# A change to a kernel

A Trainium2 kernel in raw Bass. Each change is traced through the code before it is run; then its result is given, and at the end why.

## The inputs

From the reference program:

~~~python
kernel_name = 'mk_hybrid_d1_jaxref_r4_1cff83'
~~~

The reference program's inputs, by name, type and shape:

~~~text
L0_attn_a_x: float32 [8, 1024, 256]
L0_attn_a_Wq: float32 [256, 256]
L0_attn_a_Wk: float32 [256, 256]
L0_attn_a_Wv: float32 [256, 256]
L0_attn_a_Wo: float32 [256, 256]
L0_attn_b_Wq: float32 [256, 256]
L0_attn_b_bq: float32 [256]
L0_attn_b_Wk: float32 [256, 256]
L0_attn_b_bk: float32 [256]
L0_attn_b_Wv: float32 [256, 256]
L0_attn_b_bv: float32 [256]
L0_attn_b_Wo: float32 [256, 256]
L0_attn_b_bo: float32 [256]
L0_ffn_wf: float32 [256, 256]
L0_ffn_uf: float32 [256, 256]
L0_ffn_bf: float32 [256]
L0_ffn_wi: float32 [256, 256]
L0_ffn_ui: float32 [256, 256]
L0_ffn_bi: float32 [256]
L0_ffn_wc: float32 [256, 256]
L0_ffn_uc: float32 [256, 256]
L0_ffn_bc: float32 [256]
L0_ffn_wo: float32 [256, 256]
L0_ffn_uo: float32 [256, 256]
L0_ffn_bo: float32 [256]
L0_ffn_in_c: float32 [256]
~~~

## The kernel

This version passes the check below. Parts that the changes do not touch are left out, as marked.

~~~python
from contextlib import ExitStack
import concourse.bass as bass
from concourse import mybir
F32 = mybir.dt.float32
BF16 = mybir.dt.bfloat16
I32 = mybir.dt.int32
ALU = mybir.AluOpType
ACT = mybir.ActivationFunctionType
AX = mybir.AxisListType
P = 128
B, T, D = 8, 1024, 256
H = 16
HD = D // H
NT = T // P
KT = D // P
CH = 512
HV = HD + 1
SLOT = 64
# ... lines 19 to 26 left out
MAX_UNITS = []
for i in range(NT - 1, NT // 2 - 1, -1):
    MAX_UNITS.append([(i, 0, 4, 0)])
# ... lines 30 to 35 stand in the diff
assert NU == len(EXP_UNITS)
HEADS = 4
GROUP = HEADS * NU
# ... lines 39 to 45 stand in the diff
GATES = ((WF, UF), (WI, UI), (WC, UC))
C_BQ, C_BK, C_BF, C_BI, C_BC, C_IN = (2 * n for n in range(6))
SPLIT = ((0, 0), (0, 1), (1, 0))
class Counts:
    def __init__(self):
        self.seen = {}
    def later(self, name, n=1):
        self.seen[name] = self.seen.get(name, 0) + n
        return name, self.seen[name]
    def at(self, end):
        return end[1]
    def next(self, name, n=1):
        return self.at(self.later(name, n))
# ... lines 59 to 69 left out
for phase in (1, 2):
# ... lines 71 to 76 left out
for phase in (1, 2):
# ... lines 78 to 83 left out
def norms_to(phase, which, b):
    return sum(1 for n in NORMS[:NORMS.index((phase, which, b)) + 1] if n[0] == phase)
def turned_before(phase, which, b):
    n = NORMS.index((phase, which, b))
    return KT * (TURNS.index(NORMS[n - 1]) + 1) if n else 0
def mixer_kernel(nc, x, weights, cols, rows, key_rows, masks, out):
    with ExitStack() as ctx:
# ... lines 91 to 94 left out
        sem = {}
        for name in (
            "const_in", "const_ready", "const_stored", "w_in0", "w_in1", "w_split",
            "g_act", "g_dve", "xt_act", "xt_dve", "xw_out", "xw_stored0", "xw_stored1",
            "gate", "gate_used", "state_high", "state_split", "cu", "act_step", "dve_step", "pool_step",
            "hx_in0", "hx_in1", "h_sum", "h_tanh", "h_added", "x2_out", "x2_biased",
            "sp_log", "phi_done", "q_split", "own_full", "own_taken", "kt_full", "kt_in", "sum_full", "sum_taken",
            "pv_done", "heads_ready", "heads_turned",
            "pk_low", "pk_sent0", "pk_sent1", "pk_sent2", "pk_sent3", "pk_in0", "pk_in1", "pk_in2",
            "mx_full", "mx_taken", "mx_ready", "mx_parts", "mx_turned", "mx_row", "mx_sent0", "mx_sent1",
            "ex_full", "ex_taken", "probs_used", "ot_ready", "ot_turned",
            "fin_in0", "fin_in1", "fin_sum", "fin_tanh", "fin_done", "fin_out0", "fin_out1",
        ):
            sem[name] = ctx.enter_context(nc.semaphore(name))
        for phase in (1, 2):
            for name in ("xa_full", "stat1_", "stat2_", "ln_norm", "ln_low", "pk_raw", "v_ready", "o_taken", "o_low",
# ... lines 111 to 117 left out
        W = [sb(f"w_{part}", [P, 12, KT, D], BF16) for part in ("high", "low")]
        XA = sb("x_for_attention", [P, NT, D], F32)
        XR = sb("x_residual", [P, NT, D], F32)
        XN = sb("ln", [P, NT, D], F32)
        XL = sb("ln_low", [P, NT, D], BF16)
        ON = sb("attention_out", [P, NT, D], F32)
        OL = sb("attention_out_low", [P, NT, D], BF16)
        XI = sb("ffn_h", [P, 2, 2 * D], F32)
        XW = sb("x_wo_out", [P, 2, 2 * D], F32)
        XT1 = [sb(f"ln1_turned_{part}", [P, KT, T], BF16) for part in ("high", "low")]
        XT2 = [sb(f"ln2_turned_{part}", [P, KT, T], BF16) for part in ("high", "low")]
        VB = sb("values", [P, NT, H * HV], F32)
        QK = sb("qk_block", [P, 2, T], F32)
        QKP = [sb(f"qk_{part}", [P, 2, T], BF16) for part in ("high", "low")]
# ... lines 132 to 140 left out
        CP = [sb(f"state_{part}", [P, KT, T], BF16) for part in ("high", "low")]
        TG = sb("gate_tanhs", [P, 3, CH], F32)
        CU = sb("state_part_of_h", [P, NT, D], F32)
        ST = sb("ln_stats", [P, NT, 6], F32)
# ... lines 145 to 148 left out
        COL = sb("feature_vectors", [P, 12], F32)
        ROW = sb("row_vectors", [P, 3, D], F32)
        ident = sb("identity", [P, P], BF16)
        ident32 = sb("identity_fp32", [P, P], F32)
        mask_t = sb("mask_turned", [P, P], BF16)
        mask_s = sb("mask_scores", [P, P], BF16)
# ... lines 155 to 158 left out
        V = [VB[:, :, :], MIX[:, 0:NT * H * HV].rearrange("p (n v) -> p n v", n=NT)]
        OT = MIX[:, NT * H * HV:NT * H * HV + CH]
# ... lines 161 to 169 left out
        KF = [by_head_block(QSF[:, 0:KT * T]), by_head_block(KSF[:, 0:KT * T])]
        KB = QSF[:, KT * T:KT * T + 2 * D].rearrange("p (a d) -> p a d", a=2)
        SF = KSF[:, KT * T:KT * T + 2 * KT * SW].rearrange("p (a k v) -> p a k v", a=2, k=KT)
        PT = PR[:, 8:12, :]
        U = XI[:, :, :].rearrange("p a b -> p (a b)")
        G = [ps(f"general_{n}", [P, CH], F32) for n in range(2)]
        SB = [ps(f"scores_{n}", [P, CH], F32) for n in range(2)]
        TB = [ps(f"turned_scores_{n}", [P, CH], F32) for n in range(2)]
        OB = [ps(f"out_of_heads_{n}", [P, CH], F32) for n in range(2)]
        STB = SB + TB
        XB = OB[1]
        LAST = NT - 1
        max_bank, turn_bank = {}, {}
        general_of = {"act": [], "dve": []}
        def tokens(t, b):
            return t[b].rearrange("(n p) d -> p n d", p=P)
        def pair(t, c):
            return t[:, 2 * c:2 * c + 2, :].rearrange("p n d -> p (n d)")
# ... lines 188 to 190 left out
            return columns.bitcast(BF16)[:, 1::2]
        def parts_of(r):
# ... lines 193 to 198 stand in the diff
            return LAST * (n // NT) + min(n % NT, LAST)
        def group_in(gg):
            return 0 <= gg < B * GROUPS
# ... lines 202 to 206 left out
        def _(sp):
# ... lines 208 to 223 left out
                    sp.wait_ge(sem["xw_out"], w.next("xw_out"))
# ... lines 225 to 230 left out
                sp.dma_start(XA[:, :, :], tokens(x, fb)).then_inc(sem["xa_full1"], 16)
# ... lines 232 to 234 left out
                    sp.wait_ge(sem[f"ln_norm{phase}"], 4 * norms_to(phase, "ln2", b - 1))
# ... lines 236 to 275 left out
            def store_qk(nb, r):
                sp.wait_ge(sem["pk_low"], 4 * nb + r + 1)
                store_block(nb % 2, r, parts_of(r), sem[f"pk_sent{r}"])
# ... lines 279 to 304 left out
            for b in range(-2, B + 1):
# ... lines 306 to 317 left out
                    load_h(b + 2, 3)
                if batch_in(b - 1):
# ... lines 320 to 328 stand in the diff
                    sp.wait_ge(sem["h_added"], 4 * (b + 3))
                    sp.dma_start(tokens(x2_dram, b + 2), XA[:, :, :]).then_inc(sem["x2_out"], 16)
# ... lines 331 to 336 stand in the diff
                sp.wait_ge(sem[f"xw_stored{n}"], 16 + 2 * 2 * 16 * B)
            sp.wait_ge(sem["x3_out2"], 16 * B)
            sp.wait_ge(sem["x2_out"], 16 * B)
            sp.wait_ge(sem["xt_dve"], KT * len(TURNS))
# ... lines 341 to 355 left out
        def _(pe):
# ... lines 357 to 359 left out
            def drain_general():
                for end in general.rest():
                    pe.wait_ge(sem[end[0]], w.at(end))
            def general_bank(consumer):
                end = general.turn(w.later(consumer))
                if end:
                    pe.wait_ge(sem[end[0]], w.at(end))
                place[0] += 1
                return G[(place[0] - 1) % 2]
            def turn_part(high, low, part, k, bank):
                for n in range(NT):
                    at = slice(k * P, (k + 1) * P)
                    src = low[:, n, at] if part else top(high[:, n, at])
                    mm = pe.transpose(bank[:, :].bitcast(BF16)[:, n * P:(n + 1) * P], src, ident[:, :])
                mm.then_inc(sem[("g_act", "g_dve")[k]], 1)
# ... lines 375 to 381 left out
            def by_token(bank, m, src, c, tiles=(0, 1)):
                for n in tiles:
                    t0 = (2 * c + n) * P
                    todo = [(k, xp, wp) for k in range(KT) for xp, wp in SPLIT]
                    for i, (k, xp, wp) in enumerate(todo):
                        mm = pe.matmul(bank[:, n * D:(n + 1) * D], src[xp][:, k, t0:t0 + P], W[wp][:, m, k, :],
                                       start=(i == 0), stop=(i == len(todo) - 1))
                return mm
            def gate_piece(unit, bank, first, last):
# ... lines 391 to 395 left out
                    pe.wait_ge(sem["state_split"], w.next("state_split"))
                for n in range(first, last):
                    m, k, wp, xp, src = todo[n]
                    mm = pe.matmul(bank[:, :], W[wp][:, m, k, e * P:(e + 1) * P], src[xp][:, k, c * CH:(c + 1) * CH],
                                   start=(n == 0), stop=(n == len(todo) - 1))
                if last == len(todo):
                    mm.then_inc(sem["g_act"], 1)
# ... lines 403 to 410 stand in the diff
                bank = general_bank(consumer)
                general_of[engine].append(bank)
# ... lines 413 to 482 left out
            def linear_attention(s):
# ... lines 484 to 489 left out
                    chunk_out(n)
                if j == 11 and chunk_in(n + 1) and (n + 1) % NT < LAST:
# ... lines 492 to 511 stand in the diff
                    gg, u, g = m // GROUP, m % GROUP // HEADS, (m % HEADS) ^ 1
                    r, at = 2 * (gg % 3) + g // 2, SLOT * (g % 2)
                    if m % GROUP == 0:
                        pe.wait_ge(sem[f"pk_in{gg % 3}"], 64 * (gg // 3 + 1))
                    end = scores.turn(w.later("mx_taken"))
                    if end:
                        pe.wait_ge(sem[end[0]], w.at(end))
                    bank_s = max_bank[m] = SB[place[2] % 2]
# ... lines 520 to 526 left out
                if 0 <= s < STEPS:
# ... lines 528 to 533 left out
                    bank_t = TB[s % 2]
                    mask_ex = has_mask(EXP_UNITS[ue], False)
                    for n, (j, i0, tiles, first) in enumerate(EXP_UNITS[ue]):
                        ex = pe.matmul(bank_t[:, first * P:(first + tiles) * P],
# ... lines 538 to 551 stand in the diff
                    pe.wait_ge(sem["v_ready2"], 4 * (gg // GROUPS + 1))
                if u in (0, 2) and gg:
                    pe.wait_ge(sem["o_taken2"], 2 * (gg - 1) + (1 if u == 0 else 2))
                pe.wait_ge(sem["ex_taken"], HEADS * (unit + 1))
# ... lines 556 to 568 left out
                pe.wait_ge(sem["mx_parts"], gg + 1)
# ... lines 570 to 575 left out
                             ).then_inc(sem["mx_turned"], 1)
# ... lines 577 to 582 left out
            def fill(phase, b, k):
# ... lines 584 to 588 left out
                            pe.wait_ge(sem[f"ln_low{phase}"], 4 * norms_to(phase, "ln1", nb))
# ... lines 590 to 600 left out
                                mm.then_inc(sem["g_act"], 1)
# ... lines 602 to 608 left out
                                mm.then_inc(sem["g_dve"], 1)
                if batch_in(pb):
# ... lines 611 to 623 left out
                            mm.then_inc(sem["g_dve"], 1)
# ... lines 625 to 627 left out
                            pe.wait_ge(sem[f"ln_low{phase}"], 4 * norms_to(phase, "ln2", pb))
# ... lines 629 to 637 left out
                            mm.then_inc(sem["g_act"], 1)
                    if 68 <= k < 140:
                        unit, piece = (k - 68) // 6, (k - 68) % 6
# ... lines 641 to 643 left out
            for s in STAGES:
                linear_attention(s)
# ... lines 646 to 666 stand in the diff
            w = Counts()
            def step(instruction):
                instruction.then_inc(sem["act_step"], 1)
                act.wait_ge(sem["act_step"], w.next("act_step"))
            def gate_tanh(unit, bank):
                group, g = unit // 3, unit % 3
                if group and g == 0:
                    act.wait_ge(sem["gate_used"], w.next("gate_used"))
                act.wait_ge(sem["g_act"], w.next("g_act"))
# ... lines 676 to 678 left out
                                     ).then_inc(sem["gate"], 1)
            def state_high():
                act.wait_ge(sem["gate_used"], w.next("gate_used"))
                nc.scalar.copy(flat(CP[0][:, :, :]), flat(CS[:, :, :])).then_inc(sem["state_high"], 1)
# ... lines 683 to 686 left out
            def general_in():
                act.wait_ge(sem["g_act"], w.next("g_act"))
                return general_of["act"].pop(0)[:, :]
# ... lines 690 to 718 left out
            def turned_in(dst, part):
                nc.scalar.copy(dst[part][:, 0, :], general_in().bitcast(BF16)).then_inc(sem["xt_act"], 1)
# ... lines 721 to 732 left out
                act.wait_ge(sem["mx_turned"], gg + 1)
# ... lines 734 to 736 left out
                               ).then_inc(sem["mx_row"], 1)
            def send_max(gg):
                act.wait_ge(sem["mx_row"], gg + 1)
                r = 2 * (gg % 3)
                for g in range(2):
                    for n in range(2):
                        at = 2 * NT * (2 * g + n)
                        act.dma_start(QS[SLOT * g + QROWS + n:SLOT * g + QROWS + n + 1, r:r + 2, :].rearrange(
                            "a r (b c) -> a (r b) c", c=P), MR[at:at + 2 * NT, gg % 2, :]
                            ).then_inc(sem[f"mx_sent{gg % 2}"], 16)
            def qk_in(nb, r, c):
# ... lines 748 to 760 stand in the diff
                    if phase == 1 and k == 6:
# ... lines 762 to 764 left out
                    for e, k0 in ((0, 7), (1, 31)):
                        if k in range(k0, k0 + 8, 2):
                            n = (k - k0) // 2
                            (raw_in if phase == 1 else qk_in)(nb, 2 * e + n // 2, n % 2)
# ... lines 769 to 778 stand in the diff
                    if k in (55, 57):
                        turned_in(XT2, (k - 55) // 2)
                    if k in (61, 63, 65, 67):
                        c = (k - 61) // 2
                        act.wait_ge(sem[f"xw_stored{c % 2}"], w.next(f"xw_stored{c % 2}", 16))
                        nc.scalar.copy(XW[:, c % 2, :], general_in()).then_inc(sem["xw_out"], 1)
# ... lines 785 to 795 left out
            for s in STAGES:
                b, k = s // BATCH, s % BATCH
                gg, kk = s // GROUP, s % GROUP
                if 0 <= s < STEPS:
                    exp_unit(s)
                if kk == 21 and group_in(gg):
# ... lines 802 to 812 stand in the diff
                nc.scalar.activation(a, a, ACT.Tanh).then_inc(sem["fin_tanh"], 1)
# ... lines 814 to 836 stand in the diff
                if n == 0:
# ... lines 838 to 852 left out
                else:
                    i = dve.scalar_tensor_tensor(out=rs, in0=NY[:, :], scalar=1.5, in1=rs, op0=ALU.add, op1=ALU.mult)
                    step(i)
# ... lines 856 to 862 stand in the diff
                    i.then_inc(sem["cu"], 1)
                dve.wait_ge(sem["cu"], w.next("cu", 4))
            dve.wait_ge(sem["const_in"], w.next("const_in", 64))
# ... lines 866 to 906 left out
                                  ).then_inc(sem["state_split"], 1)
# ... lines 908 to 910 left out
            def general_in():
                dve.wait_ge(sem["g_dve"], w.next("g_dve"))
                return general_of["dve"].pop(0)[:, :]
            def turned_in(dst, part):
                dve.tensor_copy(dst[part][:, 1, :], general_in().bitcast(BF16)).then_inc(sem["xt_dve"], 1)
# ... lines 916 to 941 left out
            def phi(nb, r):
                n = 4 * nb + r
                dve.wait_ge(sem["sp_log"], n + 1)
                if r % 2 and nb >= 2:
                    dve.wait_ge(sem["pv_done"], NT * (nb - 1))
                t = QK[:, r % 2, :]
                step(dve.tensor_scalar(t, t, 0.0, PHI_EPS, ALU.max, ALU.add))
                dve.tensor_tensor(KF[nb % 2][:, r // 2, :] if r % 2 else t, t, U, ALU.add).then_inc(sem["phi_done"], 1)
            def normalise(c):
                for t in (2 * c, 2 * c + 1):
                    i = dve.tensor_scalar(XN[:, t, :], XR[:, t, :], MV[:, 1, t, 0:1], RS[:, 1, t:t + 1],
                                          ALU.subtract, ALU.mult)
                i.then_inc(sem["ln_norm1"], 1)
            def plain_values_in(nb, c):
                if c == 0 and nb >= 2:
                    dve.wait_ge(sem["pv_done"], NT * (nb - 1))
                dve.tensor_copy(V[nb % 2][:, 2 * c:2 * c + 2, :].rearrange("p n (h v) -> p n h v", v=HV)[:, :, :, 0:HD],
                                general_in().rearrange("p (n h v) -> p n h v", n=2, v=HD)
                                ).then_inc(sem["v_ready1"], 1)
# ... lines 961 to 963 left out
                    dve.wait_ge(sem["mx_parts"], gg - 1)
                dve.wait_ge(sem["mx_full"], m + 1)
# ... lines 966 to 969 left out
                r.then_inc(sem["mx_taken"], 1)
            def combine(gg):
                dve.wait_ge(sem["mx_taken"], GROUP * (gg + 1))
                m = MP[:, gg % 2]
                dve.tensor_tensor(m[:, :, NT // 2:NT], m[:, :, NT // 2:NT], m[:, :, NT + NT // 2:2 * NT], ALU.max
                                  ).then_inc(sem["mx_ready"], 1)
# ... lines 976 to 984 left out
                    ).then_inc(sem["o_taken2"], 1)
            def values_in(nb, c):
                if c == 0 and nb >= 2:
                    dve.wait_ge(sem["probs_used"], NU * GROUPS * (nb - 1))
                dst = V[nb % 2][:, 2 * c:2 * c + 2, :].rearrange("p n (h v) -> p n h v", v=HV)
                bank = general_in()
                for n in range(2):
# ... lines 992 to 1041 stand in the diff
                            step(i)
                    if 70 <= k < 77:
# ... lines 1044 to 1050 stand in the diff
                if j in (1, 3, 5, 7) and chunk_in(n):
                    own_mask(n, j // 2)
                if j == 8 and chunk_in(n) and n % NT < LAST:
# ... lines 1054 to 1060 stand in the diff
            set_state()
            for s in STAGES:
                b, k = s // BATCH, s % BATCH
# ... lines 1064 to 1076 stand in the diff
                    dve.wait_ge(sem[f"fin_in{b % 2}"], w.next(f"fin_in{b % 2}", 32))
                    a = flat((XN, ON)[b % 2][:, :, :])
                    dve.tensor_tensor(a, a, flat(CU[:, :, :]), ALU.add).then_inc(sem["fin_sum"], 1)
                if b >= 1:
                    dve.wait_ge(sem["fin_tanh"], w.next("fin_tanh"))
# ... lines 1082 to 1085 left out
        def _(pool):
            w = Counts()
            def state_low():
                pool.wait_ge(sem["state_high"], w.next("state_high"))
                pool.tensor_tensor(flat(CP[1][:, :, :]), flat(CS[:, :, :]), flat(CP[0][:, :, :]), ALU.subtract
                                   ).then_inc(sem["state_split"], 1)
            pool.wait_ge(sem["const_ready"], w.next("const_ready"))
            pool.wait_ge(sem["const_stored"], w.next("const_stored", 96))
            def sum_h(fb, c):
                if fb == 0:
                    pool.wait_ge(sem["cu"], c + 1)
                pool.wait_ge(sem[f"hx_in{c % 2}"], 16 * (2 * fb + c // 2 + 1))
                pool.tensor_tensor(XI[:, c % 2, :], XI[:, c % 2, :], pair(CU, c), ALU.add).then_inc(sem["h_sum"], 1)
            def add_h(fb, c):
                if c == 0:
                    pool.wait_ge(sem["xa_full2"], 16 * (fb + 1))
                pool.wait_ge(sem["h_tanh"], 4 * fb + c + 1)
                pool.tensor_tensor(pair(XA, c), pair(XA, c), XI[:, c % 2, :], ALU.add).then_inc(sem["h_added"], 1)
            def out_low(bb, k):
                pool.wait_ge(sem["o_taken2"], 2 * (GROUPS * bb + 2 * k + 2))
                pool.tensor_tensor(OL[:, :, k * P:(k + 1) * P], ON[:, :, k * P:(k + 1) * P], upper_of(ON, k),
                                   ALU.subtract).then_inc(sem["o_low2"], 1)
# ... lines 1108 to 1112 left out
            def split_q(nb, e):
                pool.wait_ge(sem["phi_done"], 4 * nb + 2 * e + 1)
                if nb >= 2:
                    pool.wait_ge(sem["pv_done"], NT * (nb - 1))
                for odd in range(2):
# ... lines 1118 to 1125 stand in the diff
                if gg:
                    pool.wait_ge(sem["mx_turned"], gg)
# ... lines 1128 to 1131 left out
                i.then_inc(sem["pool_step"], 1)
                pool.wait_ge(sem["pool_step"], w.next("pool_step"))
                for s in range(2):
                    i = pool.tensor_tensor(parts[:, s, 1], m[:, s], parts[:, s, 0], ALU.subtract)
                i.then_inc(sem["mx_parts"], 1)
            def normalise(phase, which, src, c):
                for t in (2 * c, 2 * c + 1):
                    i = pool.tensor_scalar(XN[:, t, :], src[:, t, :], MV[:, which, t, 0:1], RS[:, which, t:t + 1],
                                           ALU.subtract, ALU.mult)
                i.then_inc(sem[f"ln_norm{phase}"], 1)
            def layer_norm(phase, which, src, b):
                done = 4 * (norms_to(phase, f"ln{which}", b) - 1)
                if (phase, which) != (1, 2):
                    pool.wait_ge(sem[f"stat{which}_{phase}"], b + 1)
                    if turned_before(phase, f"ln{which}", b):
                        pool.wait_ge(sem["xt_dve"], turned_before(phase, f"ln{which}", b))
                for c in range(4):
                    if (phase, which) != (1, 2):
                        normalise(phase, which - 1, src, c)
                        if c:
                            ln_low(phase, done, c - 1)
                    elif c:
                        ln_low(phase, done, c - 1)
                ln_low(phase, done, 3)
# ... lines 1156 to 1175 left out
            for b in range(-2, B + 1):
# ... lines 1177 to 1187 left out
                if batch_in(nb):
                    qk_low(nb, 1)
# ... lines 1190 to 1207 stand in the diff
                    out_low(b, 0)
                if group_in(GROUPS * b + 3):
# ... lines 1210 to 1234 left out
    row = [a[n] for n in ("L0_attn_b_bv", "L0_attn_b_bo", "L0_ffn_bo")]
    slope = np.float32(2.0 ** (-8.0 / H)) ** np.arange(1, H + 1, dtype=np.float32)
    bias = slope[:, None] * (np.arange(T, dtype=np.float32) - T // 2)
# ... lines 1238 to 1241 left out
        bias = bias - top
# ... lines 1243 to 1265 left out
~~~

## The check

Each version is built for the chip and then run in the instruction-level simulator with its race detector on. The run must end, and the outputs must be finite and agree with the reference within bounds. A version can fail by a data race, a semaphore race, a deadlock, NaN or inf, wrong values, a read of memory that it has not written, or a refusal by the build. The simulator fills memory that was never written with NaN and refuses most reads of bytes that still belong to an earlier tile. The race detector takes semaphore waits and drains, with what follows from them, as order. Queue order serves between TensorE's matmuls and transposes, except in the row-tile case below; on another engine it does not order a compute instruction's write after an earlier compute instruction's read, whatever the distance. It also counts as data races, when nothing orders them, two engines on one PSUM bank and 32-partition quadrant, reads included; two matmuls from different row tiles of one tiling mode into one bank and quadrant; and two Pool instructions in which different Q7 cores both read or both write the same 16 partitions, the cores being counted from each operand's start partition. A wait on an engine's compute instruction covers its earlier compute instructions. Most reads of SBUF or PSUM bytes last written under another tensor's name are refused, padding included.

## Change 1, to the kernel above

~~~diff
--- before.py
+++ after.py
@@ -30,6 +30,7 @@
     rest, other = i - 3, NT - 1 - i
     MAX_UNITS.append([(i, 4, rest, 0)] + ([(other - 1, 0, other, rest)] if other else []))
 MAX_UNITS.append([(3, 0, 4, 0)])
+MAX_UNITS = [MAX_UNITS[n] for n in (0, 1, 3, 5, 7, 2, 8, 4, 6)]
 EXP_UNITS = [[(0, 0, 4, 0)], [(1, 1, 3, 0), (3, 3, 1, 3)], [(0, 4, 4, 0)], [(2, 2, 2, 0), (6, 6, 2, 2)]]
 EXP_UNITS += [[(j, 4, 4, 0)] for j in range(1, 5)] + [[(5, 5, 3, 0), (7, 7, 1, 3)]]
 NU = len(MAX_UNITS)
@@ -39,7 +40,8 @@
 GROUPS = H // HEADS
 BATCH = GROUPS * GROUP
 STEPS = B * BATCH
-LEAD = GROUP + 8
+LEAD = GROUP + 12
+HALF_ROWS = 64
 TAIL = 9
 Q_, K_, V_, O_, WF, UF, WI, UI, WC, UC, WO, UO = range(12)
 HALF = (UF, UI, UC, UO)
@@ -193,6 +195,8 @@
             return [t[:, r % 2, :] for t in QKP]
         def batch_in(b):
             return 0 <= b < B
+        def gate_place(unit):
+            return XW[:, 0, :] if unit in (3, 9) else TG[:, unit % 3, :]
         def chunk_in(n):
             return 0 <= n < B * NT
         def sums_to(n):
@@ -320,9 +324,6 @@
                     store_residual(2, b - 1)
                 if batch_in(b):
                     load_group(GROUPS * b + 3)
-                if batch_in(b + 1):
-                    store_qk(b + 1, 2)
-                    store_qk(b + 1, 3)
                 if batch_in(b):
                     load_residual(2, b)
                 if batch_in(b + 2):
@@ -331,6 +332,8 @@
                 if batch_in(b - 1):
                     store_xw(b - 1)
                 if batch_in(b + 1):
+                    store_qk(b + 1, 2)
+                    store_qk(b + 1, 3)
                     load_group(GROUPS * (b + 1))
                     load_group(GROUPS * (b + 1) + 1)
             for n in range(2):
@@ -403,8 +406,11 @@
             def state_part():
                 pe.wait_ge(sem["state_split"], w.next("state_split"))
                 for c in range(4):
-                    by_token(general_bank("cu"), UO, CP, c).then_inc(sem["g_dve"], 1)
-                drain_general()
+                    if c >= 2:
+                        pe.wait_ge(sem["cu"], w.next("cu"))
+                    by_token(G[c % 2], UO, CP, c).then_inc(sem["g_dve"], 1)
+                for c in range(2):
+                    pe.wait_ge(sem["cu"], w.next("cu"))
             pe.wait_ge(sem["const_ready"], w.next("const_ready"))
             pe.wait_ge(sem["w_split"], w.next("w_split", 6))
             def general_for(engine, consumer):
@@ -492,20 +498,23 @@
                     keys_turned(n + 1)
                 if j == 14 and chunk_in(n):
                     chunk_turned(n)
-            def masked(bank, pieces, mask, at_end):
+            def masked(bank, pieces, mask, at_end, rows_=slice(0, P), stop=True):
                 blocks = [first + tiles - 1 if at_end else first
                           for i, k0, tiles, first in pieces if (k0 + tiles == i + 1 if at_end else i == k0)]
                 if len(blocks) == 2:
                     step = blocks[1] - blocks[0]
                     pe_out = bank[:, :].rearrange("p (a b) -> p a b", b=P)[:, blocks[0]:blocks[1] + 1:step, :]
-                    m = mask[:, :].rearrange("p (a b) -> p a b", a=1).broadcast_to([P, 2, P])
+                    m = mask[rows_, :].rearrange("p (a b) -> p a b", a=1).broadcast_to([rows_.stop - rows_.start, 2, P])
                 else:
                     pe_out = bank[:, blocks[0] * P:(blocks[0] + 1) * P]
-                    m = mask[:, :]
-                return pe.matmul(pe_out, ident[:, :], m, start=False, stop=True)
+                    m = mask[rows_, :]
+                return pe.matmul(pe_out, ident[rows_, :], m, start=False, stop=stop)
             def has_mask(pieces, at_end):
                 return any(k0 + tiles == i + 1 if at_end else i == k0 for i, k0, tiles, first in pieces)
-            def attend(s):
+            def attend(s, b, k):
+                pre, post = fill_slots(b, k)
+                for n in pre:
+                    fill_slot(s, b, k, n)
                 m = s + LEAD
                 mx = mask_max = ex = mask_ex = None
                 if 0 <= m < STEPS:
@@ -538,14 +547,30 @@
                                        KS[at:at + KROWS, r, j * P:(j + 1) * P],
                                        QS[at:at + KROWS, r, i0 * P:(i0 + tiles) * P],
                                        start=(n == 0), stop=not mask_ex)
-                if mask_max:
-                    mx = masked(bank_s, MAX_UNITS[u], mask_s, True)
+                halves = [slice(HALF_ROWS * n, HALF_ROWS * (n + 1)) for n in range(2)]
+                if (mask_max or mask_ex) and len(post) and 0 <= s < STEPS:
+                    own_row, other = s % 2, 1 - s % 2
+                    if mask_max:
+                        masked(bank_s, MAX_UNITS[u], mask_s, True, halves[other], False)
+                    if mask_ex:
+                        masked(bank_t, EXP_UNITS[ue], mask_t, False, halves[own_row], False)
+                    fill_slot(s, b, k, post[0])
+                    post = post[1:]
+                    if mask_max:
+                        mx = masked(bank_s, MAX_UNITS[u], mask_s, True, halves[own_row])
+                    if mask_ex:
+                        ex = masked(bank_t, EXP_UNITS[ue], mask_t, False, halves[other])
+                else:
+                    if mask_max:
+                        mx = masked(bank_s, MAX_UNITS[u], mask_s, True)
+                    if mask_ex:
+                        ex = masked(bank_t, EXP_UNITS[ue], mask_t, False)
                 if mx is not None:
                     mx.then_inc(sem["mx_full"], 1)
-                if mask_ex:
-                    ex = masked(bank_t, EXP_UNITS[ue], mask_t, False)
                 if ex is not None:
                     ex.then_inc(sem["ex_full"], 1)
+                for n in post:
+                    fill_slot(s, b, k, n)
             def values_unit(unit):
                 gg, u = unit // NU, unit % NU
                 if gg % GROUPS == 0 and u == 0:
@@ -646,21 +671,114 @@
                 fill(1, s // BATCH, s % BATCH)
             drain_general()
             state_part()
+            last_use = [None, None]
+            def take_bank(n, consumer):
+                if last_use[n]:
+                    pe.wait_ge(sem[last_use[n][0]], w.at(last_use[n]))
+                last_use[n] = w.later(consumer)
+                return G[n]
+            def turn_both(high, low, part):
+                for k in range(KT):
+                    turn_part(high, low, part, k, take_bank(k, ("xt_act", "xt_dve")[k]))
+                    general_of[("act", "dve")[k]].append(G[k])
+            def feature_half(bank, m, src, e, c, n, rows_, start, stop):
+                k, (wp, xp) = n // 3, SPLIT[n % 3]
+                return pe.matmul(bank[:, :], W[wp][rows_, m, k, e * P:(e + 1) * P],
+                                 src[xp][rows_, k, c * CH:(c + 1) * CH], start=start, stop=stop)
+            def gate_half(bank, unit, n, rows_, start, stop):
+                group, g = unit // 3, unit % 3
+                m, src = ((GATES[g][0], XT2), (GATES[g][1], CP))[n // 6]
+                return feature_half(bank, m, src, group % 2, group // 2, n % 6, rows_, start, stop)
+            def token_half(bank, m, src, c, n, rows_, start, stop):
+                tile, k, (xp, wp) = n // 6, n % 6 // 3, SPLIT[n % 3]
+                t0 = (2 * c + tile) * P
+                return pe.matmul(bank[:, tile * D:(tile + 1) * D], src[xp][rows_, k, t0:t0 + P],
+                                 W[wp][rows_, m, k, :], start=start, stop=stop)
+            def fill_kind(b, k):
+                u, j = k // HEADS, k % HEADS
+                if j < 3:
+                    if batch_in(b + 1):
+                        if u in (1, 2):
+                            return "qk", (0, u - 1), 4 * j, 4, 2 if j == 1 else 0
+                        if 6 <= u < 10:
+                            return "v", (u - 6) // 2, 12 * ((u - 6) % 2) + 4 * j, 4, 0
+                        if 10 <= u < 14:
+                            return "qk", (1, (u - 10) // 2), 6 * ((u - 10) % 2) + 2 * j, 2, 0
+                    if batch_in(b - 1):
+                        if u in (4, 5):
+                            return "o", u - 4, 8 * j, 8, 4 if j == 1 else 0
+                        if u in (15, 16):
+                            return "xw", u - 15, 8 * j, 8, 4 if j == 1 else 0
+                        if 17 <= u < 35:
+                            at = 3 * ((u - 17) % 3) + j
+                            if at < 8:
+                                return "gate", (u - 17) // 3, 3 * at, 3, 0
+                return None, None, 0, 0, 0
+            def fill_slots(b, k):
+                kind, pair_, first, count, pre = fill_kind(b, k)
+                return range(first, first + pre), range(first + pre, first + count)
+            def fill_slot(s, b, k, n):
+                kind, p, first, count, pre = fill_kind(b, k)
+                todo = 6 if kind == "qk" else 12
+                consumer = {"qk": "pk_raw2", "v": "v_ready2", "o": "x3_done2", "xw": "xw_out", "gate": "gate"}[kind]
+                engine = "dve" if kind in ("v", "o") else "act"
+                if n == 0:
+                    for bank in range(2):
+                        take_bank(bank, consumer)
+                    if kind == "gate" and p == 0:
+                        pe.wait_ge(sem["state_split"], w.next("state_split"))
+                whole = not 0 <= s < STEPS
+                if whole and n >= todo:
+                    return
+                last = n == (todo if whole else 2 * todo) - 1
+                for bank in range(2):
+                    half = (bank + n // todo) % 2
+                    rows_ = slice(0, P) if whole else slice(HALF_ROWS * half, HALF_ROWS * (half + 1))
+                    start, i = n == 0, n % todo
+                    if kind == "qk":
+                        mm = feature_half(G[bank], (Q_, K_)[p[1]], XT1, p[0], bank, i, rows_, start, last)
+                    elif kind == "gate":
+                        mm = gate_half(G[bank], 2 * p + bank, i, rows_, start, last)
+                    elif kind == "v":
+                        mm = token_half(G[bank], V_, XT1, 2 * p + bank, i, rows_, start, last)
+                    elif kind == "o":
+                        mm = token_half(G[bank], O_, XT2, 2 * p + bank, i, rows_, start, last)
+                    else:
+                        mm = token_half(G[bank], WO, XT2, 2 * p + bank, i, rows_, start, last)
+                    if last:
+                        mm.then_inc(sem["g_act" if engine == "act" else "g_dve"], 1)
+                        general_of[engine].append(G[bank])
+            def turns(b, k):
+                if batch_in(b + 1) and k in (0, 2):
+                    if k == 0:
+                        pe.wait_ge(sem["ln_low2"], 4 * norms_to(2, "ln1", b + 1))
+                    turn_both(XN, XL, k // 2)
+                if batch_in(b - 1) and k in (12, 14):
+                    if k == 12:
+                        pe.wait_ge(sem["o_taken2"], 2 * GROUPS * b)
+                    else:
+                        pe.wait_ge(sem["o_low2"], 2 * b)
+                    turn_both(ON, OL, k // 2 - 6)
+                if batch_in(b - 1) and k in (56, 58):
+                    if k == 56:
+                        pe.wait_ge(sem["ln_low2"], 4 * norms_to(2, "ln2", b - 1))
+                    turn_both(XN, XL, k // 2 - 28)
             pe.wait_ge(sem["w_split"], w.next("w_split", 2))
             for s in STAGES:
                 b, k = s // BATCH, s % BATCH
                 gg, kk = s // GROUP, s % GROUP
-                attend(s)
+                attend(s, b, k)
                 if kk % HEADS == HEADS - 1 and 0 < s // HEADS <= STEPS // HEADS:
                     values_unit(s // HEADS - 1)
-                if kk == 29 and group_in(gg + 1):
+                if kk == 27 and group_in(gg + 1):
                     turn_max(gg + 1)
                 if kk == 23 and group_in(gg):
                     turn_out(gg, 0)
                 if kk == 7 and group_in(gg - 1):
                     turn_out(gg - 1, 1)
-                fill(2, b, k)
-            drain_general()
+                turns(b, k)
+            for end in last_use:
+                pe.wait_ge(sem[end[0]], w.at(end))
             state_part()
         @block.scalar
         def _(act):
@@ -748,13 +866,46 @@
                 n = 4 * nb + r
                 if c == 0 and n >= 2:
                     act.wait_ge(sem["pk_low"], n - 1)
-                    act.wait_ge(sem[f"pk_sent{(r - 2) % 4}"], 48 * ((n - 2) // 4 + 1))
                 at = slice(c * CH, (c + 1) * CH)
                 src = general_in()
                 bias = (C_BK if r % 2 else C_BQ) + r // 2
-                nc.scalar.activation(QK[:, r % 2, at], src, ACT.Identity, bias=COL[:, bias:bias + 1])
-                nc.scalar.activation(QKP[0][:, r % 2, at], src, ACT.Identity,
-                                     bias=COL[:, bias:bias + 1]).then_inc(sem["pk_raw2"], 1)
+                nc.scalar.activation(QK[:, r % 2, at], src, ACT.Identity, bias=COL[:, bias:bias + 1]
+                                     ).then_inc(sem["pk_raw2"], 1)
+            def fill_softmax(b, k):
+                nb, pb, fb = b + 1, b - 1, b + 2
+                if batch_in(nb):
+                    if k in (1, 3):
+                        turned_in(XT1, k // 2)
+                    if k in (7, 11, 47, 55):
+                        for c in range(2):
+                            qk_in(nb, (7, 11, 47, 55).index(k), c)
+                if batch_in(fb) and k in (5, 9, 33, 37):
+                    c = (5, 9, 33, 37).index(k)
+                    act.wait_ge(sem["h_sum"], 4 * fb + c + 1)
+                    nc.scalar.activation(XI[:, c % 2, :], XI[:, c % 2, :], ACT.Tanh).then_inc(sem["h_tanh"], 1)
+                if batch_in(pb):
+                    if k in (13, 15):
+                        turned_in(XT2, k // 2 - 6)
+                    if k in (57, 59):
+                        turned_in(XT2, k // 2 - 28)
+                    if k in (63, 67):
+                        for c in range(2):
+                            act.wait_ge(sem[f"xw_stored{c}"], w.next(f"xw_stored{c}", 16))
+                            nc.scalar.copy(XW[:, c, :], general_in()).then_inc(sem["xw_out"], 1)
+                    if 68 <= k < 140 and (k - 68) % 12 in (10, 11):
+                        gate_in(2 * ((k - 68) // 12) + (k - 68) % 12 - 10)
+                    if k == BATCH - 1:
+                        state_high()
+            def gate_in(unit):
+                group, g = unit // 3, unit % 3
+                if unit in (4, 7, 10):
+                    act.wait_ge(sem["gate_used"], w.next("gate_used"))
+                if unit in (3, 9):
+                    act.wait_ge(sem["xw_stored0"], w.seen["xw_stored0"] + 16)
+                at = (C_BF, C_BI, C_BC)[g] + group % 2
+                nc.scalar.activation(gate_place(unit), general_in(), ACT.Tanh,
+                                     bias=COL[:, at:at + 1], scale=1.0 if g == 2 else 0.5
+                                     ).then_inc(sem["gate"], 1)
             def fill(phase, b, k):
                 nb, pb, fb = b + 1, b - 1, b + 2
                 if batch_in(nb):
@@ -769,10 +920,6 @@
                         for n in range(2):
                             if phase == 1 and k0 + 2 + 4 * n <= k < k0 + 5 + 4 * n:
                                 softplus(nb, 2 * e + n, k - k0 - 2 - 4 * n)
-                if phase == 2 and batch_in(fb) and k in (6, 8, 34, 36):
-                    c = (6, 8, 34, 36).index(k)
-                    act.wait_ge(sem["h_sum"], 4 * fb + c + 1)
-                    nc.scalar.activation(XI[:, c % 2, :], XI[:, c % 2, :], ACT.Tanh).then_inc(sem["h_tanh"], 1)
                 if batch_in(pb):
                     if k in (14, 16):
                         turned_in(XT2, k // 2 - 7)
@@ -802,11 +949,11 @@
                     heads_out(gg, 0)
                 if kk == 5 and group_in(gg - 1):
                     heads_out(gg - 1, 1)
-                if kk == 30 and group_in(gg + 1):
+                if kk == 28 and group_in(gg + 1):
                     max_rows(gg + 1)
-                if kk == 31 and group_in(gg + 1):
+                if kk == 29 and group_in(gg + 1):
                     send_max(gg + 1)
-                fill(2, b, k)
+                fill_softmax(b, k)
             for b in range(B):
                 act.wait_ge(sem["fin_sum"], w.next("fin_sum"))
                 a = flat((XN, ON)[b % 2][:, :, :])
@@ -814,23 +961,19 @@
         @block.vector
         def _(dve):
             w = Counts()
-            place = [0]
             def step(instruction):
                 instruction.then_inc(sem["dve_step"], 1)
                 dve.wait_ge(sem["dve_step"], w.next("dve_step"))
-            def taken_bank():
-                dve.wait_ge(sem["g_dve"], w.next("g_dve"))
-                place[0] += 1
-                return G[(place[0] - 1) % 2][:, :]
-            def gates(group):
+            def gates(phase, group):
                 e, c = group % 2, group // 2
                 dve.wait_ge(sem["gate"], w.next("gate", 3))
                 cs = CS[:, e, c * CH:(c + 1) * CH]
-                dve.scalar_tensor_tensor(out=TG[:, 0, :], in0=TG[:, 0, :], scalar=1.0, in1=cs,
+                first = TG[:, 0, :] if phase == 1 else gate_place(3 * group)
+                dve.scalar_tensor_tensor(out=first, in0=first, scalar=1.0, in1=cs,
                                          op0=ALU.add, op1=ALU.mult)
                 step(dve.scalar_tensor_tensor(out=TG[:, 1, :], in0=TG[:, 1, :], scalar=1.0, in1=TG[:, 2, :],
                                               op0=ALU.add, op1=ALU.mult))
-                dve.scalar_tensor_tensor(out=cs, in0=TG[:, 0, :], scalar=0.5, in1=TG[:, 1, :],
+                dve.scalar_tensor_tensor(out=cs, in0=first, scalar=0.5, in1=TG[:, 1, :],
                                          op0=ALU.mult, op1=ALU.add).then_inc(sem["gate_used"], 1)
             def newton(which, n):
                 rs = RS[:, which, :]
@@ -856,7 +999,8 @@
             NEWTON = 13
             def state_part():
                 for c in range(4):
-                    bank = taken_bank()
+                    dve.wait_ge(sem["g_dve"], w.next("g_dve"))
+                    bank = G[c % 2][:, :]
                     for n in range(2):
                         i = dve.tensor_tensor(CU[:, 2 * c + n, :], bank[:, n * D:(n + 1) * D],
                                               ROW[:, 2, :], ALU.add)
@@ -992,50 +1136,42 @@
                     i = dve.tensor_tensor(dst[:, n, :, 0:HD], bank[:, n * D:(n + 1) * D].rearrange(
                         "p (h v) -> p h v", v=HD), ROW[:, 0, :].rearrange("p (h v) -> p h v", v=HD), ALU.add)
                 i.then_inc(sem["v_ready2"], 1)
-            def fill(phase, b, k):
+            def fill_softmax(b, k):
                 nb, pb, fb = b + 1, b - 1, b + 2
                 if batch_in(nb):
-                    if k in (3, 5):
-                        turned_in(XT1, (k - 3) // 2)
-                    if k in (27, 29, 39, 41):
-                        (plain_values_in if phase == 1 else values_in)(nb, (27, 29, 39, 41).index(k))
-                    if phase == 1 and k in (13, 17, 37, 42):
-                        phi(nb, (13, 17, 37, 42).index(k))
+                    if k in (1, 3):
+                        turned_in(XT1, k // 2)
+                    if k in (31, 39):
+                        for n in range(2):
+                            values_in(nb, 2 * (31, 39).index(k) + n)
                 if batch_in(pb):
-                    if k in (15, 17):
-                        turned_in(XT2, (k - 15) // 2)
-                    if k in (19, 21, 23, 25):
-                        c = (k - 19) // 2
-                        bank = general_in()
-                        if c == 0 and phase == 1:
-                            dve.wait_ge(sem["x2_in1"], 16 * (pb + 1))
-                        if c == 0 and phase == 2:
+                    if k in (13, 15):
+                        turned_in(XT2, k // 2 - 6)
+                    if k in (19, 23):
+                        if k == 19:
                             dve.wait_ge(sem["x2_biased"], pb + 1)
-                        dve.tensor_tensor(pair(XR, c), bank, pair(XR, c), ALU.add).then_inc(sem[f"x3_done{phase}"], 1)
+                        for n in range(2):
+                            c = 2 * (19, 23).index(k) + n
+                            dve.tensor_tensor(pair(XR, c), general_in(), pair(XR, c), ALU.add
+                                              ).then_inc(sem["x3_done2"], 1)
                     if 26 <= k < 34:
                         if k == 26:
-                            dve.wait_ge(sem[f"x3_done{phase}"], 4 * (pb + 1))
+                            dve.wait_ge(sem["x3_done2"], 4 * (pb + 1))
                         i = dve.bn_stats(ST[:, k - 26, :], XR[:, k - 26, :])
                         if k == 33:
                             step(i)
                     if 34 <= k < 41:
                         for n in range(2 * (k - 34), min(2 * (k - 34) + 2, NEWTON)):
                             newton(1, n)
-                        if k == 40 and phase == 2:
+                        if k == 40:
                             dve.sem_inc(sem["stat2_2"], 1)
-                    if phase == 1 and 43 <= k < 47:
-                        if k == 43:
-                            dve.wait_ge(sem["xt_dve"], turned_before(1, "ln2", pb))
-                        normalise(k - 43)
-                    if k in (56, 58):
-                        turned_in(XT2, (k - 56) // 2)
-                    if k in (87, 105, 123, 141):
-                        gates((k - 87) // 18)
+                    if k in (57, 59):
+                        turned_in(XT2, k // 2 - 28)
+                    if k in (91, 104, 127, 140):
+                        gates(2, (91, 104, 127, 140).index(k))
                 if batch_in(fb):
                     if 62 <= k < 70:
-                        if k == 62 and phase == 1:
-                            dve.wait_ge(sem["xa_full1"], 16 * (fb + 1))
-                        if k == 62 and phase == 2:
+                        if k == 62:
                             dve.wait_ge(sem["h_added"], 4 * (fb + 1))
                         i = dve.bn_stats(ST[:, k - 62, :], XA[:, k - 62, :])
                         if k == 69:
@@ -1044,7 +1180,54 @@
                         for n in range(2 * (k - 70), min(2 * (k - 70) + 2, NEWTON)):
                             newton(0, n)
                         if k == 76:
-                            dve.sem_inc(sem[f"stat1_{phase}"], 1)
+                            dve.sem_inc(sem["stat1_2"], 1)
+            def fill(b, k):
+                nb, pb, fb = b + 1, b - 1, b + 2
+                if batch_in(nb):
+                    if k in (3, 5):
+                        turned_in(XT1, (k - 3) // 2)
+                    if k in (27, 29, 39, 41):
+                        plain_values_in(nb, (27, 29, 39, 41).index(k))
+                    if k in (13, 17, 37, 42):
+                        phi(nb, (13, 17, 37, 42).index(k))
+                if batch_in(pb):
+                    if k in (15, 17):
+                        turned_in(XT2, (k - 15) // 2)
+                    if k in (19, 21, 23, 25):
+                        c = (k - 19) // 2
+                        bank = general_in()
+                        if c == 0:
+                            dve.wait_ge(sem["x2_in1"], 16 * (pb + 1))
+                        dve.tensor_tensor(pair(XR, c), bank, pair(XR, c), ALU.add).then_inc(sem["x3_done1"], 1)
+                    if 26 <= k < 34:
+                        if k == 26:
+                            dve.wait_ge(sem["x3_done1"], 4 * (pb + 1))
+                        i = dve.bn_stats(ST[:, k - 26, :], XR[:, k - 26, :])
+                        if k == 33:
+                            step(i)
+                    if 34 <= k < 41:
+                        for n in range(2 * (k - 34), min(2 * (k - 34) + 2, NEWTON)):
+                            newton(1, n)
+                    if 43 <= k < 47:
+                        if k == 43:
+                            dve.wait_ge(sem["xt_dve"], turned_before(1, "ln2", pb))
+                        normalise(k - 43)
+                    if k in (56, 58):
+                        turned_in(XT2, (k - 56) // 2)
+                    if k in (87, 105, 123, 141):
+                        gates(1, (k - 87) // 18)
+                if batch_in(fb):
+                    if 62 <= k < 70:
+                        if k == 62:
+                            dve.wait_ge(sem["xa_full1"], 16 * (fb + 1))
+                        i = dve.bn_stats(ST[:, k - 62, :], XA[:, k - 62, :])
+                        if k == 69:
+                            step(i)
+                    if 70 <= k < 77:
+                        for n in range(2 * (k - 70), min(2 * (k - 70) + 2, NEWTON)):
+                            newton(0, n)
+                        if k == 76:
+                            dve.sem_inc(sem["stat1_1"], 1)
             for s in STAGES:
                 b, k = s // BATCH, s % BATCH
                 n, j = s // CHUNK, s % CHUNK
@@ -1054,7 +1237,7 @@
                     sum_in(n)
                 if j == 16 and chunk_in(n):
                     take_chunk(n)
-                fill(1, b, k)
+                fill(b, k)
                 if b == B and k == 50:
                     split_weights(4, 2, 0)
             state_part()
@@ -1064,13 +1247,13 @@
                 gg, kk = s // GROUP, s % GROUP
                 if 0 <= s + LEAD < STEPS:
                     max_unit(s + LEAD)
-                if kk == 27 and group_in(gg + 1):
+                if kk == 23 and group_in(gg + 1):
                     combine(gg + 1)
                 if kk == 24 and group_in(gg):
                     take_heads(gg, 0)
                 if kk == 8 and group_in(gg - 1):
                     take_heads(gg - 1, 1)
-                fill(2, b, k)
+                fill_softmax(b, k)
             state_part()
             for b in range(B + 1):
                 if b < B:
@@ -1118,8 +1301,13 @@
                     i = pool.tensor_scalar(QH[nb % 2][odd][e], QK[:, 0, :], even_odd[:, odd:odd + 1], None, ALU.mult)
                 i.then_inc(sem["q_split"], 1)
             def qk_low(nb, r):
-                pool.wait_ge(sem["pk_raw2"], 2 * (4 * nb + r + 1))
+                n = 4 * nb + r
+                pool.wait_ge(sem["pk_raw2"], 2 * (n + 1))
+                if n >= 2:
+                    pool.wait_ge(sem[f"pk_sent{(r - 2) % 4}"], 48 * ((n - 2) // 4 + 1))
                 high, low = parts_of(r)
+                pool.tensor_copy(high, QK[:, r % 2, :]).then_inc(sem["pool_step"], 1)
+                pool.wait_ge(sem["pool_step"], w.next("pool_step"))
                 pool.tensor_tensor(low, QK[:, r % 2, :], high, ALU.subtract).then_inc(sem["pk_low"], 1)
             def split_max(gg):
                 pool.wait_ge(sem["mx_ready"], gg + 1)
@@ -1190,18 +1378,18 @@
                 if group_in(GROUPS * b + 1):
                     split_max(GROUPS * b + 1)
                 if batch_in(fb):
-                    sum_h(fb, 2)
-                    sum_h(fb, 3)
+                    for c in (2, 3):
+                        sum_h(fb, c)
+                    for c in (2, 3):
+                        add_h(fb, c)
+                if batch_in(pb):
+                    layer_norm(2, 2, XR, pb)
                 if batch_in(nb):
                     qk_low(nb, 2)
-                    qk_low(nb, 3)
-                if batch_in(fb):
-                    add_h(fb, 2)
-                    add_h(fb, 3)
-                if batch_in(pb):
-                    layer_norm(2, 2, XR, pb)
                 if group_in(GROUPS * b + 2):
                     split_max(GROUPS * b + 2)
+                if batch_in(nb):
+                    qk_low(nb, 3)
                 if batch_in(fb):
                     layer_norm(2, 1, XA, fb)
                 if batch_in(b):
~~~

### Trace

1. The hunks in order.
- `MAX_UNITS` is permuted. `LEAD` becomes GROUP+12 = 48 (NU = 9, GROUP = 36), and `HALF_ROWS` is 64.
- `gate_place` sends gate units 3 and 9 to `XW[:, 0, :]`, the others to TG.
- SP: `store_qk` 2 and 3 move behind `store_xw`.
- PE: `state_part` uses G[c % 2] directly. Masks can be cut into 64-row halves. Phase-2 fills become half-row matmuls on both G banks, with `turns` and `take_bank`.
- ScalarE: `fill_softmax` and `gate_in` are new, and `qk_in` no longer writes the bf16 high part.
- VectorE: the phase-2 fill is rewritten, and `combine` moves from kk 27 to 23.
- Pool: `qk_low` makes the high part, and its calls are reordered.

2. Lead. At kk = 23 of group gg, `max_unit(s + LEAD)` has m = 36gg+71, the last unit of group gg+1. `combine(gg+1)` waits for `mx_taken` 36(gg+2), just reached by that instruction. Before, 44 and 27 gave the same m. The permutation lists indices 0 to 8 once each, and pieces carry their own (i, k0, tiles, first). How `max_unit` places its results is left out.

3. `turn_max` at kk 27 needs `mx_parts`. Can Pool be held? For group 4b+2 (k = 63), Pool first needs `h_tanh` (ScalarE k = 33, 37), `stat2_2` (k = 40) and `pk_raw2` for r = 2 (k = 47). For 4b+3 (k = 99) it needs r = 3 (k = 55), `stat1_2` (k = 76) and `out_low`'s `o_taken2` (k = 80). All come earlier. The bank that `turn_max` writes is left out.

4. `state_part`. `drain_general()` or the `last_use` waits empty both banks. c = 0, 1 write G[0], G[1]; c = 2, 3 each take `w.next("cu")`, and the final loop takes two. That is 4 against VectorE's 4 increments, and its `bank = G[c % 2]` agrees.

5. Bank hand-over. A qk fill calls `take_bank` twice on `pk_raw2`, and `qk_in` increments once per c: 2 and 2. The pairs for v, o, xw and gate agree likewise. Schedule: qk ends at k = 6, 10, 46, 54, read at 7, 11, 47, 55; o ends at 18, 22, read at 19, 23; v ends at 30, 38, read at 31, 39; xw ends at 62, 66, read at 63, 67. Turns at 0, 2, 12, 14, 56, 58 are read one step later. Pops from `general_of` follow append order, so no cycle appears.

6. Gates. Each pair p ends at k = 68+12p+9 and is read at +10 and +11. Units 2, 5, 8, 11 arrive at 90, 103, 126, 139; `gates` runs at 91, 104, 127, 140. Is TG overwritten early? Unit 4 waits for `gate_used` of group 0, which also covers units 5 and 6; unit 7 waits for group 1, covering 8 and 9; unit 10 waits for group 2. `state_high` takes the fourth increment before the next batch, so four are consumed.

7. `XW[:, 0]`. Unit 3 waits for `w.seen["xw_stored0"] + 16`, the store after the second copy into that buffer. Not raising `seen` lets the next batch wait for the same value. Its copy follows `state_high`, hence group 3's read. VectorE's read of `first` is behind `step`, whose wait covers the in-place write.

8. QKP. The removed ScalarE wait on `pk_sent` reappears in `qk_low` with the same count, before `pool.tensor_copy(high, ...)`. `pool_step` orders copy and subtract. QK reuse is held by `pk_low >= n-1`: r = 0's low part before r = 2 is written. Operands are SBUF, legal for Pool.

9. SP order. Group 4(b+1) is first scored at k = 96. Its load follows `store_xw` (67) and `store_qk` 3, whose Pool work is ready after `split_max(4b+2)` (combine at k = 59). That is in time.

10. Arithmetic of halves. `start = n == 0` clears the whole bank once; in `token_half`, tile 1's first matmul finds clear bits and overwrites. The second half of K has start False and accumulates. A half mask is `ident[rows_]` against `mask[rows_]`, so two halves sum to the full mask. `whole` changes only at batch boundaries.

11. Row tiles, the sharpest point. Bank 0 takes rows 0–63 for n < todo, then rows 64–127; bank 1 the reverse. Does n = 5 (qk) collide with n = 6? Pre is 4, 5 and post 6, 7, so scores stand between. Max uses the row tile of `(m % HEADS) ^ 1`, `other`, since 48 is a multiple of 4. For o and xw the switch 11 to 12 is likewise pre to post; v, gate and late qk switch between attends.

12. Masks: `bank_s` on `other`, `bank_t` on `own_row`, then `fill_slot(post[0])` with one matmul on each row tile, then `bank_s` on `own_row`. No semaphore stands between the two `bank_s` writes. The Trainium skill's TensorE page says MATMULs start and end in program order. Two matmuls on the same row tile presumably cannot stream together, so the fill on `other` follows the first `bank_s` write, and the second starts behind that fill. Under this reading they do not overlap.

13. The check excludes row tiles from bare queue order, though. If the detector ignores start order through an intervening matmul, step 12 is a data race at the first split mask. The printed lines do not settle how it treats it. The arrangement never puts two row tiles on one bank back to back: in the last 48 steps, where only exp scores remain, one score matmul still separates the switch.

14. Weighing. Counts, buffers and order close everywhere printed. The riskiest access is `mx = masked(bank_s, MAX_UNITS[u], mask_s, True, halves[own_row])`; `fill_slot(s, b, k, post[0])` before it, using both row tiles, is what separates the two. The forecast is a pass by a modest margin, with a row-tile PSUM race as the main alternative.

Verdict before the run: it passes the check (chance of passing: 59 in 100).

### Result

The version failed with a data race.

~~~text
PsumBankConflict: PSUM bank conflict (core 0): PE WRITE(scores_1) and the earlier PE WRITE(scores_1) both use PSUM bank 3, partitions 0-31, and nothing orders them: the earlier instruction is PE instruction #7206 and engine PE is only synchronized with PE instructions through #7201. PSUM collision: two Tensor Engine matmuls from different row tiles (stationary operands at SBUF partitions 64 and 0, tiling mode 64x128) write the same PSUM bank quadrant (partitions 0-127 and 0-127) without ordering. The PE array runs different row tiles of one tiling mode concurrently; on trn2 this is NRT error 1004 (PSUM_COLLISION) at 4 or more fp32 columns per matmul and silently wrong sums at 1-2 columns.
Prior Instruction I-9141 :  PE Matmult out=[dt.float32@scores_1_set:[[512, 128], [384, 2], [1, 128]]] in=[dt.bfloat16@mask_scores_set+8192:[[128, 64], [0, 2], [1, 128]], dt.bfloat16@identity_set+8192:[[128, 64], [1, 128]]] start_tensor_calc=False stop_tensor_calc=False tile_size=(64, 128) tile_position=(64, 0) 
Current Instruction I-9147 :  PE Matmult out=[dt.float32@scores_1_set:[[512, 128], [384, 2], [1, 128]]] in=[dt.bfloat16@mask_scores_set:[[128, 64], [0, 2], [1, 128]], dt.bfloat16@identity_set:[[128, 64], [1, 128]]] start_tensor_calc=False stop_tensor_calc=True tile_size=(64, 128) tile_position=(0, 0)  update:S[mx_full]++1
~~~

## Trying a fix

Step 13 named this: #7206, `mask_s` on row tile 64, and the later half on tile 0 both write `scores_1`; PE is synchronized only through #7201. The repair needs semaphore waits at this row-tile switch and at `n == todo` in `fill_slot`, keeping all halves.

~~~diff
--- before.py
+++ after.py
@@ -105,5 +105,5 @@
             "pk_low", "pk_sent0", "pk_sent1", "pk_sent2", "pk_sent3", "pk_in0", "pk_in1", "pk_in2",
             "mx_full", "mx_taken", "mx_ready", "mx_parts", "mx_turned", "mx_row", "mx_sent0", "mx_sent1",
-            "ex_full", "ex_taken", "probs_used", "ot_ready", "ot_turned",
+            "ex_full", "ex_taken", "probs_used", "ot_ready", "ot_turned", "mask_half", "fill_half",
             "fin_in0", "fin_in1", "fin_sum", "fin_tanh", "fin_done", "fin_out0", "fin_out1",
         ):
@@ -552,9 +552,11 @@
                     own_row, other = s % 2, 1 - s % 2
                     if mask_max:
-                        masked(bank_s, MAX_UNITS[u], mask_s, True, halves[other], False)
+                        half = masked(bank_s, MAX_UNITS[u], mask_s, True, halves[other], False)
                     if mask_ex:
-                        masked(bank_t, EXP_UNITS[ue], mask_t, False, halves[own_row], False)
+                        half = masked(bank_t, EXP_UNITS[ue], mask_t, False, halves[own_row], False)
+                    half.then_inc(sem["mask_half"], 1)
                     fill_slot(s, b, k, post[0])
                     post = post[1:]
+                    pe.wait_ge(sem["mask_half"], w.next("mask_half"))
                     if mask_max:
                         mx = masked(bank_s, MAX_UNITS[u], mask_s, True, halves[own_row])
@@ -732,4 +734,6 @@
                     return
                 last = n == (todo if whole else 2 * todo) - 1
+                if n == todo:
+                    pe.wait_ge(sem["fill_half"], w.next("fill_half"))
                 for bank in range(2):
                     half = (bank + n // todo) % 2
@@ -746,4 +750,6 @@
                     else:
                         mm = token_half(G[bank], WO, XT2, 2 * p + bank, i, rows_, start, last)
+                    if not whole and bank == 1 and n == todo - 1:
+                        mm.then_inc(sem["fill_half"], 1)
                     if last:
                         mm.then_inc(sem["g_act" if engine == "act" else "g_dve"], 1)
~~~

The wait on `mask_half` covers the first mask halves and the scores before them, so the second halves are ordered. `fill_half` does the same for both G banks between `n == todo - 1` and `n == todo`. Each wait follows its single increment on the same queue, so neither can deadlock. The risks are a second fault that the first one hid, in the moved Pool and gate work, and the exp scores' row tile, which is likely `own_row` but left out. Chance of passing: 77 in 100.

The patched version passed the check.

The run confirms that the two waits together clear the race. They order real PE writes, so the patch cures the fault, though the patched version was not run on a chip. No run tested the `fill_half` hunk alone, so its need is not proven. Given up is any overlap of the second halves with the first halves and of the G-bank halves at the switch; all half-row matmuls stay.

## Why change 1 failed

The check states the rule: queue order serves between TensorE's matmuls and transposes, "except in the row-tile case below", which is two matmuls from different row tiles of one tiling mode into one bank and quadrant. Before the change each mask was one matmul over `ident[:, :]`, all 128 rows, so no mask had a row-tile switch inside it.

The Trainium skill's PSUM page says different row tiles on one bank and quadrant at once raise error 1004 or give wrong sums. Whether these two would overlap on a chip despite the filler matmuls is unsettled.

The trace in hindsight. Step 12 reached the exact pair and wrote "No semaphore stands between the two `bank_s` writes". Taken literally that is too wide: where `post[0]` is 0, `take_bank` inside `fill_slot` can wait there, but only for readers of earlier contents of the G banks, which does not cover the first half. The step then closed the suspicion with "presumably cannot stream together". That is an inference about timing on one row tile, and it supplies no wait.

Step 13 said "The printed lines do not settle how it treats it". The check had settled it: across row tiles of one tiling mode in one bank and quadrant, queue order does not serve, so waits, drains and what follows from them have to order the two writes. Filler matmuls on the same row tiles are none of these.

Step 11 has the same flaw for G[0] and G[1] at `n == todo`. It takes scores standing between as separation, though they supply no wait that covers the earlier half. For early qk, o and xw the switch falls inside one attend, so a second race there is likely (not run without its wait). The patched version has `fill_half` at that place. Step 14's "order close everywhere printed" therefore fell too. So did its claim that `fill_slot(s, b, k, post[0])` "is what separates the two": that call brings no wait that covers the first mask half.

To carry over. When matmuls from different row tiles of one tiling mode write one PSUM bank and quadrant, find a semaphore wait or a drain, or an order that follows from these, that puts the earlier write before the later one. Other matmuls issued between them do not count as order for this check.
